# A change to a kernel

A Trainium2 kernel in raw Bass. Each change is traced through the code before it is run; then its result is given, and at the end why.

## The inputs

From the reference program:

~~~python
kernel_name = 'mk_decoder_preln_d2_seqx_r8_7fca3c'
~~~

The reference program's inputs, by name, type and shape:

~~~text
x: float32 [4, 256, 128]
ctx_1024: float32 [4, 256, 128]
mask_BxS2_ik0: int32 [4, 256]
L0_attn_wq: float32 [128, 128]
L0_attn_wk: float32 [128, 128]
L0_attn_wv: float32 [128, 128]
L0_xattn_Wq: float32 [128, 128]
L0_xattn_Wk: float32 [128, 128]
L0_xattn_Wv: float32 [128, 128]
L0_xattn_Wo: float32 [128, 128]
L0_xattn_W_bias: float32 [256, 256]
L0_ffn_w_gate: float32 [8, 128]
L0_ffn_w_in: float32 [8, 512, 128]
L0_ffn_w_out: float32 [8, 128, 512]
L1_attn_Wq: float32 [128, 128]
L1_attn_bq: float32 [128]
L1_attn_Wk: float32 [128, 128]
L1_attn_bk: float32 [128]
L1_attn_Wv: float32 [128, 128]
L1_attn_bv: float32 [128]
L1_attn_Wo: float32 [128, 128]
L1_attn_bo: float32 [128]
L1_xattn_WQ: float32 [128, 128]
L1_xattn_WK: float32 [128, 128]
L1_xattn_WV: float32 [128, 128]
L1_xattn_WO: float32 [128, 128]
L1_ffn_Wg: float32 [4, 128, 4]
L1_ffn_bg: float32 [4, 4]
L1_ffn_W1: float32 [4, 128, 512]
L1_ffn_b1: float32 [4, 512]
L1_ffn_W2: float32 [4, 512, 128]
L1_ffn_b2: float32 [4, 128]
~~~

## The kernel

This version passes the check below. Parts that the changes do not touch are left out, as marked.

~~~python
import concourse.bass as bass
from concourse import mybir
from contextlib import ExitStack
B, T, D = 4, 256, 128
H, DH = 16, 8
P = 128
NT = B * T // P
TPB = T // P
HALF = B * T // 2
HPG = 4
G = H // HPG
QUAD = P // HPG
MAXROW = 3 * DH
E0, F0 = 8, 512
E1, F1, R1 = 4, 512, 4
FC = F1 // P
FIRST_BANKS = (6, 7, 4, 5)
LN_EPS, Z_EPS = 1e-5, 1e-6
class OwnOrder:
    def __init__(self, engine, semaphore):
        self.engine, self.semaphore, self.base, self.n = engine, semaphore, 0, 0
# ... lines 22 to 24 left out
    def wait(self):
        self.engine.wait_ge(self.semaphore, self.base + self.n)
# ... lines 27 to 29 left out
    def loop(self, i, per):
        self.outer, self.per = self.base + self.n, per
        self.base, self.n = i * per + self.outer, 0
    def end(self, count):
        assert self.n == self.per, self.n
        self.base, self.n = self.outer + count * self.per, 0
def decoder_kernel(nc, w, out):
    f32, f32r, bf16 = mybir.dt.float32, mybir.dt.float32r, mybir.dt.bfloat16
    ALU, ACT, AX = mybir.AluOpType, mybir.ActivationFunctionType, mybir.AxisListType
    ds = bass.ds
    ctx = ExitStack()
    with ctx:
        def sb(name, shape, dt=f32):
            return ctx.enter_context(nc.sbuf_tensor(name, shape, dt))
        def sem(name):
# ... lines 45 to 52 stand in the diff
        first_row = sb("first_row", [P, P])
        diag = sb("diag", [P, P])
        diag_h = sb("diag_h", [P, H])
        tie0 = sb("tie0", [P, E0, E0])
        tie1 = sb("tie1", [P, E1, E1])
        wgate0 = sb("wgate0", [P, E0])
        wi0 = sb("wi0", [P, E0, F0 // P, D])
        wo0 = sb("wo0", [P, E0, F0 // P, D])
        wqkv1 = sb("wqkv1", [P, 3, D])
        bqkv1 = sb("bqkv1", [P, 3, D])
# ... lines 63 to 70 left out
        selr = sb("selr", [P, 2, G, 2, P], f32r)
        mean_w = sb("mean_w", [P, P])
        halfs = sb("halfs", [P, NT])
        v1_tok = sb("v1_tok", [P, NT, D])
        k1hi = sb("k1hi", [P, B * T], f32r)
        k1lo = sb("k1lo", [P, B * T], f32r)
        maskf = sb("maskf", [P, NT])
        early = ExitStack()
        def sb_early(name, shape, dt=f32):
            return early.enter_context(nc.sbuf_tensor(name, shape, dt))
        rope = sb_early("rope", [P, 2, T])
        w0 = sb_early("w0", [P, 5, D])
        ctxT = sb_early("ctxT", [P, B * T])
        wctx = sb_early("wctx", [P, 4, D])
        wx0 = sb_early("wx0", [P, 2, D])
        wbiasT = sb_early("wbiasT", [P, TPB, T])
        expbT = sb_early("expbT", [P, TPB, T])
        ek = sb_early("ek", [P, TPB, B, D])
        ekv = sb_early("ekv", [P, TPB, B, D])
        v_tok = sb_early("v_tok", [P, NT, D])
        early.close()
        w1hi = sb("w1hi", [P, E1, F1], f32r)
        w1lo = sb("w1lo", [P, E1, F1], f32r)
        w2hi = sb("w2hi", [P, E1, FC, D], f32r)
        w2lo = sb("w2lo", [P, E1, FC, D], f32r)
# ... lines 96 to 102 left out
        xnT = sb("xnT", [P, B * T])
        big = sb("big", [P, 8192])
        bigr = sb("bigr", [P, 8192], f32r)
        ps = ctx.enter_context(nc.psum_tensor("ps", [P, 8, 512], f32))
        w1f = wo0[:, 0:E1, :, :].rearrange("p e c d -> p e (c d)")
        w2f = wi0[:, 0:E1, :, :]
        sel = big[:, 4096:6144].rearrange("p (a g i m) -> p a g i m", a=2, g=G, i=2)
# ... lines 110 to 115 left out
        qk = sb("qk", [P, G, 2, T], f32r)
        km = bigr[:, 4096:8192].rearrange("p (h t) -> p h t", h=H)
        vaug = sb("vaug", [P, TPB, H, QUAD])
        nmax = sb("nmax", [P, TPB, G, P])
        prob = big[:, 0:4096].rearrange("p (s n) -> p s n", s=8)
        oT = big[:, 6144:7168].rearrange("p (g t) -> p g t", g=G)
# ... lines 122 to 138 left out
        AT = 2 * (D + H)
# ... lines 140 to 160 left out
        rs = sb("rs", [P, TPB, H])
        S = {}
        def s(name):
            if name not in S:
                S[name] = sem(name)
            return S[name]
        LAYERS = ("at0", "xa0", "ff0", "at1", "xa1", "ff1")
# ... lines 168 to 177 left out
        def place(t):
            return TPB - 1 - t
# ... lines 180 to 184 left out
        def pipelined(slot, beside={}, early={}):
            for b in range(B + 1):
                for k in range(H):
# ... lines 188 to 192 left out
        def lagging(k, b, lag):
            h = k - lag
            b, h = (b, h) if h >= 0 else (b - 1, h + H)
            return (b, h) if 0 <= b < B else None
        @block.sync
        def _(sp):
            def load(name, dst, src):
                sp.dma_start(dst, src).then_inc(s("ld_" + name), 16)
            load("x", x[:, :, :], w["x"].rearrange("(n p) d -> p n d", p=P))
            load("w0", w0[:, :, :], w["w0"])
            load("rope", rope[:, :, :], w["rope"])
            load("sel", sel, w["sel"])
            load("sel", one_row[:, :], w["one_row"])
            load("xa0", wx0[:, :, :], w["wx0"])
            load("xa0", wbiasT[:, :, :], w["wbiasT"])
            load("gate0", wgate0[:, :], w["wgate0"])
            load("gate0", tie0[:, :, :], w["tie0"].partition_broadcast(P))
            load("at1", wqkv1[:, :, :], w["wqkv1"])
            load("at1", bqkv1[:, :, :], w["bqkv1"].partition_broadcast(P))
            load("at1", wo1[:, :], w["wo1"])
            load("at1", bo1[:, :], w["bo1"].partition_broadcast(P))
            load("at1", sincos[:, :, :], w["sincos"])
            load("at1", diag[:, :], w["diag"])
# ... lines 216 to 223 stand in the diff
            load("ff1", b1[:, :, :], w["b1"])
            load("ff1", b2[:, :], w["b2"])
            load("ff1", tie1[:, :, :], w["tie1"].partition_broadcast(P))
            load("ff1", sel_e[:, :, :], w["sel_e"])
            load("ff0", wi0[:, :, :, :], w["wi0"])
            load("ff0", wo0[:, :, :, :], w["wo0"])
            def padded_keys(L):
                for n in range(B * G):
                    g = n % G
                    sp.wait_ge(s(L + "_stkev"), n + 1)
                    for j in range(HPG):
                        rows = slice(QUAD * j, QUAD * j + QUAD)
                        sp.dma_start(km[rows, HPG * g + j, :].bitcast(f32), qk[rows, g, 1, :].bitcast(f32)
                                     ).then_inc(s(L + "_km%d" % g), 16)
            sp.wait_ge(s("const"), 6)
            padded_keys("at0")
            sp.wait_ge(s("we_pe"), E0)
            load("w1", w1f, w["w1"])
            load("w1", w2f, w["w2"])
            padded_keys("xa1")
            rows = out.rearrange("(n p) d -> p n d", p=P)
            for hf in range(2):
                n = slice(4 * hf, 4 * hf + 4)
                sp.wait_ge(s("final"), hf + 1)
                sp.dma_start(rows[:, n, :], x[:, n, :]).then_inc(s("stored"), 16)
            sp.wait_ge(s("stored"), 32)
        @block.gpsimd
        def _(pool):
# ... lines 252 to 254 left out
            pool.memset(mean_w[:, :], 1.0 / T).then_inc(s("const"), 1)
            pool.memset(nmax[:, :, :, :], 0.0).then_inc(s("const"), 1)
            pool.memset(vaug[:, :, :, :], 0.0).then_inc(s("const"), 1)
            pool.memset(km[:, :, :].bitcast(f32), 0.0).then_inc(s("const"), 1)
            pool.wait_ge(s("const"), 5)
            pool.memset(vaug[:, :, :, DH:DH + 1], 1.0).then_inc(s("const"), 1)
            pool.wait_ge(s("const"), 6)
            pool.memset(cwT[:, :, :].bitcast(f32), 0.0).then_inc(s("ff1_zero"), 1)
            pool.memset(sel_er[:, :, :].bitcast(f32), 0.0).then_inc(s("ff1_zero"), 1)
            pool.memset(first_row[:, :], 0.0).then_inc(s("at1_row"), 1)
            pool.wait_ge(s("at1_row"), 1)
            pool.memset(first_row[0:1, :], 1.0).then_inc(s("at1_row"), 1)
            def rstds(L, hf):
                n = slice(4 * hf, 4 * hf + 4)
# ... lines 269 to 282 stand in the diff
                pool.wait_ge(s("at0_rot"), 4 + 2 * (n + 1))
                pool.tensor_tensor(rot1[1][:, a, :], rot1[1][:, a, :], rot2[1][:, a, :], ALU.add).then_inc(s("at0_sum1"), 1)
            pool.wait_ge(s("ctx_mx"), 1)
            for k in range(TPB):
                pool.tensor_tensor(ek[:, k, :, :], ek[:, k, :, :],
                                   ctx_max[:, 2, k:k + 1, :].broadcast_to([P, B, D]), ALU.subtract).then_inc(s("ctx_kd"), 1)
            pool.wait_ge(s("ld_xa0"), 32)
            pool.tensor_tensor(expbT[:, :, :], wbiasT[:, :, :], wbiasT[:, :, :], ALU.subtract).then_inc(s("ctx_kd"), 1)
            for n, a in enumerate((1, 0)):
                pool.wait_ge(s("at0_hi"), 2 + n + 1)
# ... lines 293 to 299 stand in the diff
                c = slice(hf * HALF, hf * HALF + HALF)
                pool.wait_ge(s("xa0_rec"), hf + 1)
                pool.wait_ge(s("xa0_dne"), 2 * hf + 2)
                pool.tensor_tensor(ratio[:, c], ratio[:, c], weights[:, c], ALU.mult).then_inc(s("xa0_rat"), 1)
            for hf in range(2):
                rstds("xa0", hf)
# ... lines 306 to 318 stand in the diff
                pool.tensor_tensor(prod[:, n % 2, 0:4, :], prod[:, n % 2, 0:4, :], prod[:, n % 2, 4:8, :], ALU.add
                                   ).then_inc(s("ff0_ps"), 1)
            for hf in range(2):
                rstds("at1", hf)
            pool.wait_ge(s("ld_at1"), 8 * 16)
            for i in range(2):
                pool.tensor_copy(rv[:, i, :, 2 * D:2 * D + 2], sincos[:, :, :]).then_inc(s("at1_rvc"), 1)
            pool.wait_ge(s("ln_xn"), ln("at1", NT) + NT)
            pool.tensor_tensor(x[:, :, :], x[:, :, :], bo1[:, :].unsqueeze(1).broadcast_to([P, NT, D]), ALU.add
# ... lines 328 to 334 stand in the diff
            def round_(r):
                for u in range(2 * E1):
                    U, hf = 2 * E1 * r + u, u // E1
                    c = slice(hf * HALF, hf * HALF + HALF)
                    pool.wait_ge(s("ff1_cmb"), 2 + U + 1)
                    pool.wait_ge(s("ff1_pad"), 2 + U)
                    pool.tensor_tensor(cur[:, c], cur[:, c], yw[:, u % 2, :], ALU.add).then_inc(s("ff1_pad"), 1)
            with pool.Fori(0, R1) as r:
                round_(r)
        @block.scalar
        def _(act):
            for L in ("at0", "xa1"):
                act.sem_inc(s(L + "_exp"), 2)
# ... lines 348 to 357 left out
            def context(tiles):
                for n in tiles:
# ... lines 360 to 363 left out
                    act.activation(v1_tok[:, n, :], ps[:, 4 + n % 2, 2 * D:3 * D], ACT.Copy).then_inc(s("ctx_ev"), 1)
            def evacuate_stack(L, b, g, bank=6):
                act.wait_ge(s(L + "_stk"), G * b + g + 1)
                act.activation(qk[:, g, :, :], ps[:, bank, :].rearrange("p (a t) -> p a t", a=2),
                               ACT.Identity, bias=one_row[:, :]).then_inc(s(L + "_stkev"), 1)
            def evacuate_first_stacks(L):
                for g in range(G):
# ... lines 371 to 377 left out
            for hf in range(2):
                evacuate_xnT("at0", hf)
            for hf in range(2):
                act.wait_ge(s("at0_v"), hf + 1)
                act.activation(v_tok[:, 4 * hf:4 * hf + 4, :], ps[:, 6 + hf, :].rearrange("p (n d) -> p n d", d=D),
# ... lines 383 to 385 left out
            evacuate_first_stacks("at0")
# ... lines 387 to 397 left out
            def attention(L, causal, early={}):
                def slot(k, b):
                    if stack := stacked(STACKED_SLOTS, k, b):
                        evacuate_stack(L, *stack)
                    if b == B and not causal and k == AFT_SLOT + 1:
                        evacuate_aft_sums(0)
                    if head := lagging(k, b, 7):
                        bb, h = head
                        act.wait_ge(s(L + "_s"), H * bb + h + 1)
                        if h % HPG == 0:
                            act.wait_ge(s(L + "_pv"), G + G * bb + h // HPG - 1)
                        c = slice(P if causal else 0, TPB * T)
                        act.activation(prob[:, h % 8, c], ps[:, 2 + h % 2, c], ACT.Exp, scale=DH ** -0.5
                                       ).then_inc(s(L + "_exp"), 1)
                    if k in (1, 9) and b >= 1:
                        gg = k // 8
                        act.wait_ge(s(L + "_pv"), G + G * (b - 1) + 2 * gg + 2)
                        act.activation(oT[:, 2 * gg:2 * gg + 2, :], ps[:, 4, :].rearrange("p (g t) -> p g t", g=2),
                                       ACT.Copy).then_inc(s(L + "_oT"), 1)
                    if causal and k == 14 and b >= 1:
# ... lines 418 to 420 left out
                pipelined(slot, {9: lambda: evacuate_xnT("ff1", 0, 1)} if causal else {}, early)
            attention("at0", False)
# ... lines 423 to 440 left out
            def rounded_weights(experts):
                for e in experts:
                    act.activation(w1hi[:, e, :], w1f[:, e, :], ACT.Copy)
                    act.activation(w2hi[:, e, :, :], w2f[:, e, :, :], ACT.Copy).then_inc(s("w1_hi"), 1)
# ... lines 445 to 516 left out
            evacuate_xnT("xa1", 0, 6)
            rounded_queries(0, 0)
            evacuate_first_stacks("xa1")
            attention("xa1", True, {4: lambda: evacuate_xnT("xa1", 1, 7), 6: lambda: rounded_queries(1, 7)})
# ... lines 521 to 562 left out
        def _(dve):
            own = OwnOrder(dve, s("dve_own"))
            v = nc.vector
            for L in ("at0", "xa1"):
                dve.sem_inc(s(L + "_red"), 2)
                dve.sem_inc(s(L + "_mrg"), 1)
# ... lines 569 to 580 left out
            def ln_normalise(L, hf):
                dve.wait_ge(s("ln_rstd"), ln(L, 2) + hf + 1)
                for n in range(4 * hf, 4 * hf + 4):
                    v.tensor_scalar(xn[:, n, :], x[:, n, :], mv[:, n, 0:1], rstd[:, n:n + 1], ALU.subtract, ALU.mult
                                    ).then_inc(s("ln_xn"), 1)
            dve.wait_ge(s("ld_x"), 16)
            ln_stats("at0", 0)
            ln_stats("at0", 1)
            ln_normalise("at0", 0)
            ln_normalise("at0", 1)
# ... lines 591 to 593 left out
            def rotate(hf, n, a):
                for part_, dst in enumerate((rot1[hf], rot2[hf])):
                    dve.wait_ge(s("at0_qk"), 4 * hf + 2 * n + part_ + 1)
                    v.tensor_tensor(dst[:, a, :].rearrange("p (b t) -> p b t", b=2),
                                    ps[:, 2 * a + part_, :].rearrange("p (b t) -> p b t", b=2),
                                    rope[:, part_:part_ + 1, :].broadcast_to([P, 2, T]), ALU.mult
                                    ).then_inc(s("at0_rot"), 1)
            def rotated_sum(n, a):
                dve.wait_ge(s("at0_rot"), 2 * (n + 1))
                v.tensor_tensor(rot1[0][:, a, :], rot1[0][:, a, :], rot2[0][:, a, :], ALU.add).then_inc(s("at0_sum"), 1)
            def rotated_rest(n, a):
                dve.wait_ge(s("at0_hi"), n + 1)
                v.tensor_tensor(qlo[:, a, 0:HALF], rot1[0][:, a, :], qhi[:, a, 0:HALF].bitcast(f32), ALU.subtract
# ... lines 607 to 624 left out
            def attention(L, causal, next_layer, beside={}, early={}):
                def slot(k, b):
                    p = b - 1
                    if b == B and k == AFT_SLOT:
                        dve.wait_ge(s(L + "_res"), TPB + 2 * TPB)
                        ln_stats(next_layer, 0)
                    if b == B and not causal and k == AFT_SLOT + 1:
                        reciprocal_weights(0)
                    if b == B and k == AFT_SLOT + 1:
                        ln_normalise(next_layer, 0)
                    if b < B:
# ... lines 636 to 649 stand in the diff
                    if causal and k == 15 and p >= 0:
                        dve.wait_ge(s(L + "_wo"), p + 1)
                        xb = x[:, ds(TPB * p, TPB), :]
                        v.tensor_tensor(xb, xb, ps[:, 7, 0:TPB * D].rearrange("p (t d) -> p t d", t=TPB), ALU.add
                                        ).then_inc(s(L + "_res"), TPB)
                def outputs(b, t):
                        dve.wait_ge(s(L + "_o"), TPB * b + t + 1)
                        o = ps[:, 7, :].rearrange("p (h c) -> p h c", c=QUAD)
                        v.reciprocal(rs[:, t, :].unsqueeze(2), o[:, :, DH:DH + 1]).then_inc(s(L + "_rs"), 1)
                        dve.wait_ge(s(L + "_rs"), TPB * b + t + 1)
                        on = v.tensor_tensor(oN[:, t, :].rearrange("p (h d) -> p h d", d=DH), o[:, :, 0:DH],
                                             rs[:, t, :].unsqueeze(2).broadcast_to([P, H, DH]), ALU.mult)
                        if causal:
                            on.then_inc(s(L + "_on1"), 1)
                            dve.wait_ge(s(L + "_on1"), TPB * b + t + 1)
                            v.tensor_tensor(odif[:, t:t + 1, :], vmean[:, ds(b, 1), :], oN[:, t:t + 1, :],
                                            ALU.subtract).then_inc(s(L + "_odif"), 1)
                            dve.wait_ge(s(L + "_odif"), TPB * b + t + 1)
                            v.scalar_tensor_tensor(oN[:, t, :], odif[:, t, :], maskf[:, ds(TPB * b + t, 1)],
                                                   oN[:, t, :], ALU.mult, ALU.add).then_inc(s(L + "_on"), 1)
                        else:
                            on.then_inc(s(L + "_on"), 1)
                            dve.wait_ge(s(L + "_on"), 1 + TPB * b + t + 1)
                            xb = x[:, ds(TPB * b + t, 1), :]
                            v.tensor_tensor(xb, xb, oN[:, t:t + 1, :], ALU.add).then_inc(s(L + "_res"), 1)
# ... lines 675 to 677 left out
            attention("at0", False, "xa0")
# ... lines 679 to 681 left out
            for hf in range(2):
# ... lines 683 to 685 left out
                v.scalar_tensor_tensor(yT[:, c], gate_q[:, c], 1.0, ratio[:, c], ALU.add, ALU.mult
                                       ).then_inc(s("xa0_y"), 1)
            for hf in range(2):
                dve.wait_ge(s("xa0_o"), hf + 1)
                xb = x[:, 4 * hf:4 * hf + 4, :]
                v.tensor_tensor(xb, xb, ps[:, hf, :].rearrange("p (n d) -> p n d", d=D), ALU.add
# ... lines 692 to 694 left out
            def gates_before(lps, bias, tie, n, E):
# ... lines 696 to 699 left out
                else:
                    own.step(v.tensor_tensor(lv3, lps, bias, ALU.add))
# ... lines 702 to 708 left out
                own.step(v.tensor_tensor(gt4, gt4, eq4, ALU.add))
                own.step(v.tensor_reduce(rank[:, 0:m], gt[:, 0:m * E].rearrange("p (m f) -> p m f", f=E), AX.X, ALU.add))
                own.step(v.tensor_scalar(selh[:, 0:m], rank[:, 0:m], 2.0, 0.5, ALU.is_lt, ALU.mult))
                own.step(v.tensor_tensor(lsel[:, 0:m], selh[:, 0:m], lv, ALU.mult))
                own.step(v.tensor_reduce(half_sum[:, 0:n], lsel[:, 0:m].rearrange("p (n e) -> p n e", e=E), AX.X, ALU.add))
                return v.tensor_tensor(dif[:, 0:m].rearrange("p (n e) -> p n e", e=E), lv3,
                                       half_sum[:, 0:n].unsqueeze(2).broadcast_to([P, n, E]), ALU.subtract)
# ... lines 716 to 722 left out
            v.scalar_tensor_tensor(cw[:, :], dif[:, :], 1.0, selh[:, :], ALU.add, ALU.mult).then_inc(s("ff0_cw"), 1)
            dve.wait_ge(s("ff0_cw"), 1)
            for n in range(NT + 1):
# ... lines 726 to 730 left out
                if n >= 1:
                    m = n - 1
                    dve.wait_ge(s("ff0_ps"), m + 1)
                    v.tensor_reduce(yT[:, m * D:m * D + D], prod[:, m % 2, 0:4, :].rearrange("p e d -> p d e"), AX.X, ALU.add
                                    ).then_inc(s("ff0_red"), 1)
                    dve.wait_ge(s("ff0_red"), m + 1)
                    own.mark(v.tensor_tensor(x[:, m, :], x[:, m, :], yT[:, m * D:m * D + D], ALU.add))
                    if m == NT // 2:
                        ln_stats("at1", 0)
            def k1_rest():
                for hf in range(2):
                    c = slice(hf * HALF, hf * HALF + HALF)
                    dve.wait_ge(s("ctx_hi"), hf + 1)
                    v.tensor_tensor(k1lo[:, c], ps[:, 6 + hf, :], k1hi[:, c].bitcast(f32), ALU.subtract
# ... lines 745 to 750 left out
            def project(b):
# ... lines 752 to 755 left out
                heads = ps[:, 0, :].rearrange("p (t g d) -> p t g d", t=TPB, d=DH)
                own.step(v.tensor_reduce(mxq[:, i, 0:TPB, :], heads, AX.X, ALU.max))
                v.tensor_tensor(qk1[:, i, :, :].rearrange("p t (g d) -> p t g d", d=DH), heads,
                                mxq[:, i, 0:TPB, :].unsqueeze(3).broadcast_to([P, TPB, 2 * H, DH]),
                                ALU.subtract).then_inc(s("at1_sub"), 1)
            def normalise(b):
                i = b % 2
                dve.wait_ge(s("at1_ex"), b + 1)
                heads = qk1[:, i, :, :].rearrange("p t (g d) -> p t g d", d=DH)
                sums = sumq[:, i, 0:TPB, :]
                own.step(v.tensor_reduce(sums, heads, AX.X, ALU.add))
                own.step(v.reciprocal(sums, sums))
                v.tensor_tensor(heads, heads, sums.unsqueeze(3).broadcast_to([P, TPB, 2 * H, DH]), ALU.mult
                                ).then_inc(s("at1_nrm"), 1)
            def blocks(b):
                if b >= 1:
                    dve.wait_ge(s("at1_out"), b)
                for a in range(2):
# ... lines 774 to 777 left out
                    last = v.tensor_tensor(halves[:, :, D:D + H],
                                           ps[:, KV + a, 2 * D:2 * D + 2].unsqueeze(2).broadcast_to([P, 2, H]),
                                           diag_h[:, :].unsqueeze(1).broadcast_to([P, 2, H]), ALU.mult)
                last.then_inc(s("at1_bd"), 1)
            def outputs(b):
# ... lines 783 to 786 left out
                own.step(v.tensor_scalar(den[:, :, :, :], both[:, :, :, D:D + H], Z_EPS, None, ALU.max))
                own.step(v.reciprocal(den[:, :, :, :], den[:, :, :, :]))
                for t in range(TPB):
                    own.mark(v.tensor_tensor(att2[:, t, :, :].rearrange("p a (h d) -> p a h d", d=DH),
                                             both[:, t, :, 0:D].rearrange("p a (h d) -> p a h d", d=DH),
                                             den[:, t, :, :].unsqueeze(3).broadcast_to([P, 2, H, DH]), ALU.mult))
                own.wait()
                v.tensor_tensor(att[:, b % 2, :, :], att2[:, :, 0, :], att2[:, :, 1, :], ALU.add).then_inc(s("at1_att"), 1)
# ... lines 795 to 798 left out
            blocks(0)
# ... lines 800 to 802 left out
            blocks(1)
# ... lines 804 to 806 left out
            blocks(2)
            outputs(2)
            blocks(3)
            outputs(3)
            dve.wait_ge(s("at1_bo"), 1)
            for hf in range(2):
                dve.wait_ge(s("at1_wo"), hf + 1)
                xb = x[:, 4 * hf:4 * hf + 4, :]
                own.mark(v.tensor_tensor(xb, xb, ps[:, KV + hf, :].rearrange("p (n d) -> p n d", d=D), ALU.add))
                ln_stats("xa1", hf)
            def queries_rest(hf, bank):
                c = slice(hf * HALF, hf * HALF + HALF)
                dve.wait_ge(s("xa1_hi"), hf + 1)
# ... lines 820 to 831 stand in the diff
            def split_cur(hf):
                c = slice(hf * HALF, hf * HALF + HALF)
                own.step(v.tensor_copy(xhi[:, c], cur[:, c]))
                v.tensor_tensor(xlo[:, c], cur[:, c], xhi[:, c].bitcast(f32), ALU.subtract).then_inc(s("ff1_xs"), 1)
            def gate_a(Hf, r, bank=7):
                dve.wait_ge(s("ff1_lg"), Hf + 1)
                gates_before(ps[:, bank, 0:4 * E1].rearrange("p (n e) -> p n e", e=E1),
                             bg1[:, ds(r, 1), :].broadcast_to([P, 4, E1]), tie1[:, :, :], 4, E1
                             ).then_inc(s("ff1_dif"), 1)
            def first_gates():
# ... lines 842 to 844 left out
            attention("xa1", True, "ff1", {12: first_gates},
                      {1: lambda: ln_normalise("xa1", 1), 6: lambda: queries_rest(1, 7), 8: constants})
            def gate_b(Hf):
                m = 4 * E1
                dve.wait_ge(s("ff1_th"), Hf + 1)
                own.step(v.scalar_tensor_tensor(cw[:, 0:m], dif[:, 0:m], 1.0, selh[:, 0:m], ALU.add, ALU.mult))
# ... lines 851 to 853 left out
                v.tensor_tensor(cwhl[:, :, E1:2 * E1], c3, r3.bitcast(f32), ALU.subtract).then_inc(s("ff1_cwd"), 1)
            def split_gelus(U, u):
                for c in range(FC):
# ... lines 857 to 860 left out
                    v.tensor_tensor(glo[:, u % 2, c, :], ps[:, c, :], ghi[:, u % 2, c, :].bitcast(f32), ALU.subtract
                                    ).then_inc(s("ff1_glo"), 1)
            def combine(U, u):
# ... lines 864 to 866 left out
                v.scalar_tensor_tensor(yw[:, u % 2, :], ps[:, 4 + u % 2, :], b2[:, u % E1:u % E1 + 1], cwb[:, u, :],
                                       ALU.add, ALU.mult).then_inc(s("ff1_cmb"), 1)
            def add_experts(hf):
                dve.wait_ge(s("fin_T"), hf + 1)
                xb = x[:, 4 * hf:4 * hf + 4, :]
                v.tensor_tensor(xb, xb, ps[:, hf, :].rearrange("p (n d) -> p n d", d=D), ALU.add).then_inc(s("final"), 1)
# ... lines 873 to 907 left out
        def _(pe):
            for L in ("at0", "xa1"):
                pe.sem_inc(s(L + "_pv"), G)
# ... lines 911 to 932 left out
            for hf in range(2):
                transpose_xn("at0", hf)
            pe.wait_ge(s("ld_w0"), 16)
            pe.wait_ge(s("ln_xnT"), ln("at0", 2) + 1)
            rotary_projections(0)
            for hf in range(2):
                pe.wait_ge(s("ln_xnT"), ln("at0", 2) + hf + 1)
# ... lines 940 to 946 left out
            def attention(L, causal, k_hi, k_lo, half_ready, before_first, aft_sums=None, beside={}, early={}):
                sides = ((qhi[:, 0, :], qlo[:, 0, :]), (k_hi, k_lo))
                def stack_side(b, g, side, bank, rows):
                    c, o = slice(b * T, b * T + T), ps[:, bank, side * T:side * T + T]
                    pe.matmul(o, selr[rows, side, g, 0, :], sides[side][0][rows, c], start=True, stop=False)
                    return pe.matmul(o, selr[rows, side, g, 1, :], sides[side][1][rows, c], start=False, stop=True)
                def first_stacks():
                    pe.wait_ge(*half_ready[0])
                    for g in range(G):
                        rows = slice(QUAD * g, QUAD * g + QUAD)
                        stack_side(0, g, 0, FIRST_BANKS[g], rows)
                        stack_side(0, g, 1, FIRST_BANKS[g], rows).then_inc(s(L + "_stk"), 1)
                def stack_queries(b, g):
                    if g == 0 and b * T % HALF == 0:
                        pe.wait_ge(*half_ready[b * T // HALF])
                    pe.wait_ge(s(L + "_stkev"), G * b + g)
                    stack_side(b, g, 0, 6, slice(0, P))
                def stack_keys(b, g):
                    stack_side(b, g, 1, 6, slice(0, P)).then_inc(s(L + "_stk"), 1)
                def max_scores(b, h):
                    g, rows, keys = h // HPG, slice(0, P), km[:, h, :]
                    if b == 0 and g < 2:
                        rows = slice(QUAD * (h % HPG), QUAD * (h % HPG) + QUAD)
                        keys = qk[rows, g, 1, :]
                        pe.wait_ge(s(L + "_stkev"), g + 1)
                    elif h % HPG == 0:
                        pe.wait_ge(s(L + "_km%d" % g), 16 * HPG * (b + 1))
# ... lines 974 to 981 stand in the diff
                        if b == 0:
                            pe.wait_ge(s(L + "_km%d" % (h // HPG)), 16 * HPG)
                        pe.wait_ge(s(L + "_mrg"), 1 + G * b + h // HPG + 1)
                    pe.wait_ge(s(L + "_exp"), H * b + h + 1)
# ... lines 986 to 1019 stand in the diff
                    pe.wait_ge(s(L + "_red"), 2 + H * b + HPG * g + HPG)
                    pe.wait_ge(s(L + "_mrg"), G * b + g + 1)
                    for t in range(TPB):
                        last = pe.transpose(ps[:, 5, t * P:t * P + P], nmax[:, place(t), g, :], ident[:, :])
                    last.then_inc(s(L + "_t"), 1)
                def values(b, g):
# ... lines 1026 to 1032 stand in the diff
                            first = P if causal and t else 0
                            last = pe.matmul(ps[QUAD * j:QUAD * j + QUAD, 4, (g % 2) * T + first:(g % 2) * T + T],
                                             vaug[:, t, h, :], prob[:, h % 8, place(t) * T + first:place(t) * T + T],
                                             start=(t == 0), stop=(t == TPB - 1))
                    last.then_inc(s(L + "_pv"), 1)
                def token_rows(b, t):
                    if t == 0:
                        pe.wait_ge(s(L + "_oT"), 1 + 2 * b + 2)
                        if causal:
                            pe.wait_ge(s(L + "_res"), TPB + TPB * b)
                    pe.wait_ge(s(L + "_on"), TPB * b + t + 1)
                    for g in range(G):
# ... lines 1045 to 1058 left out
                def slot(k, b):
                    if aft_sums and b == B and k == AFT_SLOT:
                        pe.wait_ge(s(L + "_red"), 2 + H * B)
# ... lines 1062 to 1067 left out
                    if k % HPG == 1 and (group := lagging(k, b, 5)):
                        transposed_maxima(group[0], group[1] // HPG)
                    if k % HPG == 0 and (group := lagging(k, b, 12)):
                        values(group[0], group[1] // HPG)
                    if k in (11, 12) and b >= 1:
                        token_rows(b - 1, k - 11)
                    if causal and k in (14, 15) and b >= 1:
# ... lines 1075 to 1078 left out
            def aft_sums(hf):
                pe.wait_ge(s("ctx_ek"), 2)
                pe.wait_ge(s("ctx_ekv"), 1)
                for a, src in enumerate((ek, ekv)):
                    for bl in range(2):
                        for t in range(TPB):
                            last = pe.matmul(ps[:, 2 * hf + a, bl * T:bl * T + T], src[:, t, 2 * hf + bl, :],
# ... lines 1086 to 1089 left out
            attention("at0", False, qhi[:, 1, :], qlo[:, 1, :], ((s("at0_lo"), 2), (s("at0_lo1"), 2)),
# ... lines 1091 to 1123 left out
            for b in range(B):
                for k in range(TPB):
                    last = pe.matmul(ps[:, 5, b * D:b * D + D], mean_w[:, :], v1_tok[:, TPB * b + k, :],
# ... lines 1127 to 1164 left out
            def turned_queries(b, a):
# ... lines 1166 to 1169 left out
                rows = (qk1, qk1c)[a]
                for t in range(TPB):
                    last = pe.matmul(ps[:, QT + a, t * 2 * P:(t + 1) * 2 * P], rows[:, b % 2, t, 0:D], turn[:, t, :, :],
                                     start=True, stop=True)
                last.then_inc(s("at1_qT"), 1)
            def keys_values(b, a):
                if b >= 1:
                    pe.wait_ge(s("at1_bd"), b)
                rows = (qk1, qk1c)[a]
                for t in range(TPB):
                    last = pe.matmul(ps[:, KV + a, 0:2 * D + 2], rows[:, b % 2, t, D:2 * D], rv[:, b % 2, t, :],
# ... lines 1181 to 1191 left out
            def attend(b):
# ... lines 1193 to 1198 left out
                for t in range(TPB):
                    for a in range(2):
                        for z in range(2):
                            last = pe.matmul(ps[:, OUT + t, a * (D + H):(a + 1) * (D + H)], qT[:, b % 2, a, t, z, :],
                                             bd[:, a, z * (D + H):(z + 1) * (D + H)], start=(z == 0), stop=(z == 1))
# ... lines 1204 to 1220 left out
                plain_side(b)
                attend(b - 1)
                complement_side(b)
            feature_rows(B - 2)
            attend(B - 1)
            feature_rows(B - 1)
            pe.wait_ge(s("at1_aTe"), B)
            for hf in range(2):
                for n in range(4):
                    r = 4 * hf + n
# ... lines 1231 to 1237 stand in the diff
                          ).then_inc(s("xa1_q"), 1)
            transpose_xn("xa1", 0, 6)
            query_projection(0, 0)
            cur = xnT
            def logits(Hf, hf, r, bank=7):
                pe.wait_ge(s("ff1_ctev"), Hf + 1)
                for n in range(4):
                    tile = 4 * hf + n
                    last = pe.matmul(ps[:, bank, n * E1:n * E1 + E1], cur[:, tile * P:tile * P + P],
                                     wg1[:, ds(r, 1), :], start=True, stop=True)
# ... lines 1248 to 1257 left out
            def late_tokens():
                pe.wait_ge(s("xa1_stkev"), G)
                transpose_xn("xa1", 1, 7)
            attention("xa1", True, k1hi[:, :], k1lo[:, :], ((s("xa1_lo"), 1), (s("xa1_lo"), 2)), lambda: None,
                      beside={8: lambda: transpose_xn("ff1", 0, 1), 11: first_logits},
                      early={3: late_tokens, 5: lambda: query_projection(1, 7)})
            pe.wait_ge(s("w1_lo"), 2 * E1)
            def up(U, u):
# ... lines 1266 to 1268 left out
                for k in range(FC):
                    pe.wait_ge(s("ff1_glo"), FC * U + k + 1)
                    f = slice(k * P, k * P + P)
                    pe.matmul(ps[:, k, :], w1hi[:, e, f], xhi[:, c], start=True, stop=False)
                    pe.matmul(ps[:, k, :], w1lo[:, e, f], xhi[:, c], start=False, stop=False)
                    pe.matmul(ps[:, k, :], w1hi[:, e, f], xlo[:, c], start=False, stop=True).then_inc(s("ff1_up"), 1)
# ... lines 1275 to 1279 left out
            def down(U, u):
# ... lines 1281 to 1283 left out
                for k in range(FC):
                    pe.wait_ge(s("ff1_glo"), 4 + FC * U + k + 1)
                    pe.matmul(o, w2hi[:, e, k, :], ghi[:, u % 2, k, :], start=(k == 0), stop=False)
                    pe.matmul(o, w2lo[:, e, k, :], ghi[:, u % 2, k, :], start=False, stop=False)
                    last = pe.matmul(o, w2hi[:, e, k, :], glo[:, u % 2, k, :], start=False, stop=(k == FC - 1))
# ... lines 1289 to 1333 left out
def shape_constants():
    import numpy as np
    f = np.float32
    c = {"ident": np.eye(P, dtype=f)}
    inv_freq = (f(1.0) / f(10000.0) ** (np.arange(0, DH, 2, dtype=f) / f(DH))).astype(f)
    angle = np.outer(np.arange(T, dtype=f), inv_freq).astype(f)
    pair = (np.arange(D) % DH) // 2
    sign = np.where(np.arange(D) % 2 == 0, -1, 1).astype(f)
    c["rope"] = np.ascontiguousarray(np.stack([np.cos(angle)[:, pair].T, np.sin(angle)[:, pair].T * sign[:, None]], 1)).astype(f)
    sel = np.zeros((P, 2, G, 2, P), f)
    for g in range(G):
        for j in range(HPG):
            for d in range(DH):
                src = (HPG * g + j) * DH + d
                for side, parts in enumerate(((0, 1, 0), (0, 0, 1))):
                    for copy, part in enumerate(parts):
                        sel[src, side, g, part, QUAD * j + DH * copy + d] = 1
# ... lines 1351 to 1359 stand in the diff
    head = np.arange(D) // DH
    c["diag"] = (head[:, None] == head[None, :]).astype(f)
    c["diag_h"] = (head[:, None] == np.arange(H)[None, :]).astype(f)
    for n, E in (("tie0", E0), ("tie1", E1)):
        c[n] = (np.arange(E)[None, :] < np.arange(E)[:, None]).astype(f)
    c["sel_e"] = np.ascontiguousarray(np.broadcast_to(
        (np.arange(2 * E1)[:, None] % E1 == np.arange(E1)[None, :])[:, :, None], (2 * E1, E1, P))).astype(f)
    return c
def laid_out(a):
    import numpy as np
    T_ = lambda m: np.ascontiguousarray(np.asarray(m).T)
    swap = np.arange(D) ^ 1
    w = {
        "x": np.asarray(a["x"]).reshape(B * T, D),
        "ctxT": T_(np.asarray(a["ctx_1024"]).reshape(B * T, D)),
        "w0": np.stack([T_(a["L0_attn_wq"]), T_(np.asarray(a["L0_attn_wq"])[swap]), T_(a["L0_attn_wk"]),
                        T_(np.asarray(a["L0_attn_wk"])[swap]), T_(a["L0_attn_wv"])], 1),
        "wctx": np.stack([T_(a["L0_xattn_Wk"]), T_(a["L0_xattn_Wv"]), np.asarray(a["L1_xattn_WV"]),
                          np.asarray(a["L1_xattn_WK"])], 1),
        "wx0": np.stack([T_(a["L0_xattn_Wq"]), T_(a["L0_xattn_Wo"])], 1),
        "wbiasT": T_(a["L0_xattn_W_bias"]).reshape(TPB, P, T).transpose(1, 0, 2),
# ... lines 1381 to 1383 left out
        "wqkv1": np.stack([np.asarray(a["L1_attn_W" + n]) for n in "qkv"], 1),
        "bqkv1": np.stack([np.asarray(a["L1_attn_b" + n]) for n in "qkv"], 0),
        "wo1": np.asarray(a["L1_attn_Wo"]),
        "bo1": np.asarray(a["L1_attn_bo"]),
        "wx1": np.stack([np.asarray(a["L1_xattn_WQ"]), np.asarray(a["L1_xattn_WO"])], 1),
        "mask": np.asarray(a["mask_BxS2_ik0"]).reshape(NT, P).T,
# ... lines 1390 to 1398 left out
def kernel(**inputs):
# ... lines 1400 to 1404 left out
    w = {n[3:]: nc.dram_tensor(n, m.shape, mybir.dt.from_np(m.dtype), kind="ExternalInput").ap() for n, m in arrays.items()}
    out = nc.dram_tensor("out", (B * T, D), mybir.dt.float32, kind="ExternalOutput").ap()
    decoder_kernel(nc, w, out)
    r = run_bass_kernel_spmd(nc, [arrays], core_ids=[0])
    return np.asarray(r.results[0]["out"]).reshape(B, T, D)
~~~

## The check

Each version is built for the chip and then run in the instruction-level simulator with its race detector on. The run must end, and the outputs must be finite and agree with the reference within bounds. A version can fail by a data race, a semaphore race, a deadlock, NaN or inf, wrong values, a read of memory that it has not written, or a refusal by the build. The simulator fills memory that was never written with NaN and refuses most reads of bytes that still belong to an earlier tile. The race detector takes semaphore waits and drains, with what follows from them, as order. Queue order serves between TensorE's matmuls and transposes, except in the row-tile case below; on another engine it does not order a compute instruction's write after an earlier compute instruction's read, whatever the distance. It also counts as data races, when nothing orders them, two engines on one PSUM bank and 32-partition quadrant, reads included; two matmuls from different row tiles of one tiling mode into one bank and quadrant; and two Pool instructions in which different Q7 cores both read or both write the same 16 partitions, the cores being counted from each operand's start partition. A wait on an engine's compute instruction covers its earlier compute instructions. Most reads of SBUF or PSUM bytes last written under another tensor's name are refused, padding included.

## Change 1, to the kernel above

~~~diff
--- before.py
+++ after.py
@@ -45,8 +45,8 @@
             return ctx.enter_context(nc.semaphore(name))
         x = sb("x", [P, NT, D])
         ident = sb("ident", [P, P])
-        identb = sb("identb", [P, P], bf16)
-        trib = sb("trib", [P, TPB + 1, P], bf16)
+        later = sb("later", [P, TPB, P])
+        masked = sb("masked", [P, 2, TPB + 1, P])
         one_row = sb("one_row", [P, 1])
         sincos = sb("sincos", [P, TPB, 2])
         turn = sb("turn", [P, TPB, 2, P])
@@ -216,8 +216,7 @@
             load("at1", diag_h[:, :], w["diag_h"])
             load("at1", turn[:, :, :, :], w["turn"])
             load("xa1", wx1[:, :, :], w["wx1"])
-            load("xa1", trib[:, :, :], w["tri"])
-            load("xa1", identb[:, :], w["identb"])
+            load("xa1", later[:, :, :], w["later"])
             load("xa1", mask_i[:, :], w["mask"])
             load("ff1", wg1[:, :, :], w["wg1"])
             load("ff1", bg1[:, :, :], w["bg1"].partition_broadcast(P))
@@ -269,14 +268,11 @@
                 pool.wait_ge(s("ln_mv"), ln(L, NT) + 4 * hf + 4)
                 own.step(pool.tensor_scalar(vare[:, n], mv[:, n, 1], LN_EPS, None, ALU.add))
                 pool.tensor_tensor(rstd[:, n], vare[:, n], halfs[:, n], ALU.pow).then_inc(s("ln_rstd"), 1)
-            def attention_values(L, vals, after=lambda b: None):
-                for b in range(B):
-                    for g in range(G):
-                        pool.wait_ge(s(L + "_pv"), G * b + g + 1)
-                        pool.tensor_copy(vaug[:, :, HPG * g:HPG * g + HPG, 0:DH],
-                                         vals[:, ds(TPB * b, TPB), HPG * DH * g:HPG * DH * (g + 1)]
-                                         .rearrange("p k (h d) -> p k h d", d=DH)).then_inc(s(L + "_vaug"), 1)
-                    after(b)
+            def head_values(L, vals, b, g):
+                pool.wait_ge(s(L + "_pv"), G * b + g + 1)
+                pool.tensor_copy(vaug[:, :, HPG * g:HPG * g + HPG, 0:DH],
+                                 vals[:, ds(TPB * b, TPB), HPG * DH * g:HPG * DH * (g + 1)]
+                                 .rearrange("p k (h d) -> p k h d", d=DH)).then_inc(s(L + "_vaug"), 1)
             for hf in range(2):
                 rstds("at0", hf)
             for n, a in enumerate((1, 0)):
@@ -293,7 +289,9 @@
                 pool.tensor_tensor(qlo[:, a, HALF:2 * HALF], rot1[1][:, a, :], qhi[:, a, HALF:2 * HALF].bitcast(f32),
                                    ALU.subtract).then_inc(s("at0_lo1"), 1)
             pool.wait_ge(s("at0_vev"), 2)
-            attention_values("at0", v_tok)
+            for b in range(B):
+                for g in range(G):
+                    head_values("at0", v_tok, b, g)
             pool.wait_ge(s("ctx_ek"), 1)
             pool.tensor_tensor(ekv[:, :, :, :], ek[:, :, :, :], ekv[:, :, :, :], ALU.mult).then_inc(s("ctx_ekv"), 1)
             def ratios(hf):
@@ -306,13 +304,16 @@
                 ratios(hf)
             for hf in range(2):
                 rstds("ff0", hf)
-            def weights_rest(e):
+            def weights_rest(e, side):
                 pool.wait_ge(s("w1_hi"), e + 1)
-                pool.tensor_tensor(w1lo[:, e, :], w1f[:, e, :], w1hi[:, e, :].bitcast(f32), ALU.subtract
-                                   ).then_inc(s("w1_lo"), 1)
-                pool.tensor_tensor(w2lo[:, e, :, :], w2f[:, e, :, :], w2hi[:, e, :, :].bitcast(f32), ALU.subtract
-                                   ).then_inc(s("w1_lo"), 1)
-            weights_rest(0)
+                if side == 0:
+                    pool.tensor_tensor(w1lo[:, e, :], w1f[:, e, :], w1hi[:, e, :].bitcast(f32), ALU.subtract
+                                       ).then_inc(s("w1_lo"), 1)
+                else:
+                    pool.tensor_tensor(w2lo[:, e, :, :], w2f[:, e, :, :], w2hi[:, e, :, :].bitcast(f32), ALU.subtract
+                                       ).then_inc(s("w1_lo"), 1)
+            weights_rest(0, 0)
+            weights_rest(0, 1)
             for n in range(NT):
                 pool.wait_ge(s("ff0_pa"), n + 1)
                 pool.wait_ge(s("ff0_pd"), n + 1)
@@ -328,7 +329,21 @@
                                ).then_inc(s("at1_bo"), 1)
             for hf in range(2):
                 rstds("xa1", hf)
-            attention_values("xa1", v1_tok, lambda b: weights_rest(b + 1) if b + 1 < E1 else None)
+            def masked_probabilities(b, h):
+                pool.wait_ge(s("xa1_exp"), 2 + H * b + h + 1)
+                blocks = prob[:, h % 8, P:P + TPB * P].rearrange("p (t q) -> p t q", t=TPB)
+                pool.affine_select(blocks, blocks, [[0, TPB], [1, P]], ALU.is_ge, 0.0, base=0, channel_multiplier=-1
+                                   ).then_inc(s("xa1_sel"), 1)
+            for b in range(B + 1):
+                for k in range(H):
+                    if k % HPG == 1 and b < B:
+                        head_values("xa1", v1_tok, b, k // HPG)
+                    if k == 3 and b + 1 < E1:
+                        weights_rest(b + 1, 0)
+                    if k == 11 and b + 1 < E1:
+                        weights_rest(b + 1, 1)
+                    if head := lagging(k, b, 7):
+                        masked_probabilities(*head)
             for hf in range(2):
                 rstds("ff1", hf)
             cur = xnT
@@ -636,14 +651,25 @@
                         dve.wait_ge(s(L + "_mx"), H * b + k + 1)
                         g, j = k // HPG, k % HPG
                         col = QUAD * j + MAXROW
-                        v.tensor_reduce(nmax[:, :, g, col:col + 1],
-                                        ps[:, k % 2, :].rearrange("p (t k) -> p t k", t=TPB), AX.X, ALU.max,
-                                        negate=True).then_inc(s(L + "_red"), 1)
+                        if causal:
+                            dve.wait_ge(s(L + "_red"), H * b + k + 1)
+                            for t in range(TPB):
+                                at, n = place(t) * T, (t + 1) * P
+                                last = v.tensor_tensor_reduce(
+                                    masked[:, k % 2, 0:2, :] if t else masked[:, k % 2, 2:3, :],
+                                    ps[:, k % 2, at:at + n].rearrange("p (c q) -> p c q", q=P),
+                                    later[:, TPB - 1 - t:TPB, :], 1.0, -3.0e38, ALU.add, ALU.max,
+                                    nmax[:, place(t), g, col:col + 1])
+                            last.then_inc(s(L + "_red"), 1)
+                        else:
+                            v.tensor_reduce(nmax[:, :, g, col:col + 1],
+                                            ps[:, k % 2, :].rearrange("p (t k) -> p t k", t=TPB), AX.X, ALU.max,
+                                            negate=True).then_inc(s(L + "_red"), 1)
                     if k % HPG == 1 and (group := lagging(k, b, 5)):
                         bb, g = group[0], group[1] // HPG
                         dve.wait_ge(s(L + "_t"), G * bb + g + 1)
-                        v.tensor_tensor(qk[:, g, 0, :], ps[:, 5, 0:T], qk[:, g, 0, :].bitcast(f32), ALU.add
-                                        ).then_inc(s(L + "_mrg"), 1)
+                        v.tensor_tensor(qk[:, g, 0, :], qk[:, g, 0, :].bitcast(f32), ps[:, 5, 0:T],
+                                        ALU.subtract if causal else ALU.add).then_inc(s(L + "_mrg"), 1)
                     if k in (11, 12) and p >= 0:
                         t = k - 11
                         outputs(p, t)
@@ -820,12 +846,12 @@
                 v.tensor_tensor(qlo[:, 0, c], ps[:, bank, :], qhi[:, 0, c].bitcast(f32), ALU.subtract
                                 ).then_inc(s("xa1_lo"), 1)
             def constants():
-                dve.wait_ge(s("ld_xa1"), 64)
                 dve.wait_ge(s("ld_ff1"), 6 * 16)
                 dve.wait_ge(s("ff1_zero"), 2)
                 own.mark(v.tensor_copy(sel_er[0:2 * E1, :, :], sel_e[:, :, :]))
                 own.mark(v.tensor_scalar(maskf[:, :], mask_i[:, :], 0, None, ALU.not_equal))
                 own.wait()
+            dve.wait_ge(s("ld_xa1"), 48)
             ln_normalise("xa1", 0)
             queries_rest(0, 0)
             cur = xnT
@@ -974,8 +1000,9 @@
                     pe.wait_ge(s(L + "_red"), H * b + h + 1)
                     for t in range(TPB):
                         at = place(t) * T
-                        last = pe.matmul(ps[:, h % 2, at:at + T], qk[rows, g, 0, t * P:t * P + P], keys,
-                                         start=(t == 0 or not causal), stop=not causal)
+                        seen = (t + 1) * P if causal else T
+                        last = pe.matmul(ps[:, h % 2, at:at + seen], qk[rows, g, 0, t * P:t * P + P], keys[:, 0:seen],
+                                         start=True, stop=True)
                     return last
                 def exp_scores(b, h):
                     if h % HPG == 0:
@@ -986,34 +1013,14 @@
                     for t in range(TPB):
                         at, first = place(t) * T, P if causal and t else 0
                         last = pe.matmul(ps[:, 2 + h % 2, at + first:at + T], km[:, h, t * P:t * P + P],
-                                         qk[:, h // HPG, 0, first:T], start=(t == 0 or not causal), stop=not causal)
-                    return last
-                def max_masks(h):
-                    for t in range(TPB):
-                        at = place(t) * T
-                        last = pe.matmul(ps[:, h % 2, at + t * P:at + T], identb[:, :], trib[:, 0:TPB - t, :],
-                                         start=False, stop=(t == TPB - 1))
-                    return last
-                def exp_masks(h):
-                    for t in range(TPB):
-                        at = place(t) * T
-                        last = pe.matmul(ps[:, 2 + h % 2, at + t * P:at + t * P + P], identb[:, :],
-                                         trib[:, TPB, :], start=False, stop=(t == TPB - 1))
+                                         qk[:, h // HPG, 0, first:T], start=True, stop=True)
                     return last
                 def scores(k, b):
                     head = lagging(k, b, 7)
                     if b < B:
-                        new = max_scores(b, k)
+                        max_scores(b, k).then_inc(s(L + "_mx"), 1)
                     if head:
-                        old = exp_scores(*head)
-                    if causal and b < B:
-                        new = max_masks(k)
-                    if causal and head:
-                        old = exp_masks(head[1])
-                    if b < B:
-                        new.then_inc(s(L + "_mx"), 1)
-                    if head:
-                        old.then_inc(s(L + "_s"), 1)
+                        exp_scores(*head).then_inc(s(L + "_s"), 1)
                 def transposed_maxima(b, g):
                     if b == 0 and g == 0:
                         pe.wait_ge(s(L + "_stkev"), G)
@@ -1026,7 +1033,10 @@
                     pe.wait_ge(s(L + "_vaug"), G * b + g + 1)
                     if g % 2 == 0:
                         pe.wait_ge(s(L + "_oT"), TPB * b + g // 2 + 1)
-                    pe.wait_ge(s(L + "_exp"), 2 + H * b + HPG * g + HPG)
+                    if causal:
+                        pe.wait_ge(s("xa1_sel"), H * b + HPG * g + HPG)
+                    else:
+                        pe.wait_ge(s(L + "_exp"), 2 + H * b + HPG * g + HPG)
                     for t in range(TPB):
                         for j in range(HPG):
                             h = HPG * g + j
@@ -1231,7 +1241,7 @@
                     last = pe.matmul(ps[:, KV + hf, n * D:n * D + D], attT[:, r * P:r * P + P], wo1[:, :],
                                      start=True, stop=True)
                 last.then_inc(s("at1_wo"), 1)
-            pe.wait_ge(s("ld_xa1"), 64)
+            pe.wait_ge(s("ld_xa1"), 48)
             def query_projection(hf, bank):
                 pe.wait_ge(s("ln_xnT"), ln("xa1", 2) + hf + 1)
                 pe.matmul(ps[:, bank, :], wx1[:, 0, :], xnT[:, hf * HALF:hf * HALF + HALF], start=True, stop=True
@@ -1351,9 +1361,7 @@
     c["sel"] = sel
     c["one_row"] = (np.arange(P) % QUAD == MAXROW).astype(f).reshape(P, 1)
     row, col = np.arange(P)[:, None], np.arange(P)[None, :]
-    later_key, earlier_query = np.where(col > row, -1e9, 0), np.where(row > col, -1e9, 0)
-    c["tri"] = np.stack([later_key, np.full((P, P), -1e9), earlier_query], 1).astype(np.dtype("bfloat16"))
-    c["identb"] = np.eye(P, dtype=np.dtype("bfloat16"))
+    c["later"] = np.stack([np.zeros((P, P)), np.where(col > row, -1e9, 0)], 1).astype(f)
     idx = (f(np.pi / 2) * np.arange(1, T + 1, dtype=f) / f(T)).astype(f)
     c["sincos"] = np.ascontiguousarray(np.stack([np.sin(idx), np.cos(idx)], 1).reshape(TPB, P, 2).transpose(1, 0, 2)).astype(f)
     c["turn"] = np.ascontiguousarray(np.eye(P, dtype=f)[:, None, None, :] * c["sincos"][:, :, :, None]).astype(f)
~~~

### Trace

1. The diff in order.
 - SBUF: `identb` and `trib` go; `later` [P,2,P] and `masked` [P,2,3,P] come, both f32.
 - Loads on `ld_xa1`: four become three.
 - Pool: `attention_values` becomes `head_values` per group; `weights_rest` gets a side.
 - Pool in xa1: a slot loop with `masked_probabilities`, an in-place `affine_select` on `prob`, semaphore `xa1_sel`.
 - DVE: causal maxima through `tensor_tensor_reduce` into `masked` and `nmax`; the merge subtracts when causal.
 - DVE: the `ld_xa1` wait moves ahead of the attention and becomes 48.
 - PE: max scores cover only seen keys, the mask matmuls go, and `values` waits on `xa1_sel`; `ld_xa1` 48.
 - Host: `later` replaces `tri` and `identb`.

2. Space and loads. Removed: 256 + 768 = 1024 bytes per partition. Added: 1024 + 3072 = 4096. The growth is 3 KiB and the total cannot be formed from the printed lines. `ld_xa1` now receives `wx1`, `later` and `mask_i`, 3 x 16 = 48; both printed waits ask 48. Is `later` landed before its first read? The DVE wait stands before `ln_normalise("xa1", 0)`, ahead of `attention("xa1", ...)`. It is, and `mask_i` in `constants` is covered too.

3. Max scores. `place(0)`=1, `place(1)`=0. Query block t=0 writes columns 256:384 with keys 0:128; t=1 writes 0:256 with keys 0:256. Does the second `start=True` harm the first? It clears written-bits over the bank but no data, as the Trainium skill's PSUM page says, and nothing accumulates afterwards. Columns 384:512 stay unwritten; does DVE read them? It reads `at:at+n` with n=(t+1)*128, so 256:384 and 0:256. No.

4. Mask values. For t=0, in1 is `later[:, 1:2]`, -1e9 where key col > query row. For t=1 it is `later[:, 0:2]`: zeros for keys 0 to 127, triangle for 128 to 255. Shapes are [P,1,128] and [P,2,128] on in0, in1 and out alike. One input is PSUM and the other SBUF, and all start at partition 0, so neither the two-PSUM-input rule nor the quadrant hazard applies. The accumulator goes to `nmax[:, place(t), g, col]`, the place the old reduction filled and the transpose reads.

5. Sign. Query and key rows at MAXROW start at 1 from `one_row`, so the maximum is m+1. The old code stored -(m+1) and added; the new one stores m+1 and subtracts, leaving -m. The other nmax columns are zero, and at0 keeps `negate` with add. at0 left negative values in `nmax`; all four columns of a group are rewritten before `transposed_maxima` waits `_red` at 2+16b+4g+4. Values agree.

6. `masked` reuse. Head i waits `_red` >= i+1 with 2 preset, so i-1 increments have come and heads 0 to i-2 are finished. Head 0 passes with 2, head 1 passes with 2, and head 2 needs 3, met by head 0. The same slot was last written by i-2, so that write is ordered. Within a head the parts 2:3 and 0:2 are disjoint, and the increment on the t=1 instruction covers t=0. A `nmax` column is rewritten one b later: group g's merge on DVE has waited `_t` at slot 4g+5, ahead of the rewrite at slot 4g of the next b (group 3: slot 1 against slot 12).

7. PSUM banks. Max bank h%2: PE waits `_red` >= H*b+h+1, so DVE has left head h-2. Exp bank 2+h%2: PE waits `_exp` in the same form. For b=0 and g<2, head h uses row tile 32*(h%4), and the other row tile's write of h-2 was already consumed before that wait passed. The removed masks carried the `_mx` and `_s` increments; they now sit on the last score matmul of each kind. Order holds.

8. Exp and select. Exp scores write 256:512 for keys 0 to 127, and 128:256 for keys 128 to 255 with queries 128 to 255. ACT reads 128:512, all written. The select takes columns 128:384 as two blocks: 128:256 is the diagonal of t=1 and 256:384 the diagonal of t=0. The condition is q - p >= 0, with partition as key and q as query; a later key gets 0.0. `values` reads 128:256 and 256:512, where queries 128 to 255 against keys 0 to 127 need no mask. Could exp of an unmasked later key overflow? That needs a scaled excess above about 88 with DH=8 and scale 0.354. Unlikely for normalised inputs.

9. Orders on `prob`. Pool waits `xa1_exp` >= 2+i+1, head i done. PE waits `xa1_sel` >= 16b+4g+4, with no preset and one increment per head. ACT rewrites slots of group G' only when `_pv` shows group G'-2 consumed, which follows its selects. Pool's overlap with ACT is therefore closed through PE. All Pool operands start at partition 0, so cores keep their own partitions, and GpSimd touches SBUF only.

10. Can Pool's in-order queue lock up? `head_values(b,g)` at slot 4g+1 waits `_pv` >= 4b+g+1, that is `values(b-1,g)`. For g=3, b=1: slot 13 needs values(0,3) at PE slot 8, which needs the select of head 15 at Pool slot 6 of the same b. Earlier, so it moves. `values(b,g)` at 4g+12 needs select 4g+3 at Pool slot 4g+10. For b=0, `_pv` is preset to 4, so the first copies pass.

11. The tail. Pool now reaches `rstds("ff1", 0)` only after select (3,15) at slot 6 of b=4. DVE's `ln_normalise("ff1", 0)` at AFT_SLOT+1 waits for it. Select (3,15) needs exp, hence the merge of group 3 on DVE at slot 1. A cycle would need AFT_SLOT = 0; its value is left out. PE takes the transposes at slot 8, which leaves room for a later slot, and the printed lines show no cycle.

12. Weights. Expert 0 gives 2 increments and b=0,1,2 give 6 more, total 8 = 2*E1, PE's wait. The call sites of `rounded_weights` are left out, but the printed ACT attention slots contain none that would hold back slot 3.

13. Weighing. Masks, signs, columns and counts agree. The riskiest new access is the in-place select on `prob`, closed by `xa1_sel` before `values` and `_pv` before the next exp. What remains is the unseen AFT_SLOT and the builder's acceptance of the two new instructions. The forecast is that the version passes.

Verdict before the run: it passes the check (chance of passing: 79 in 100).

### Result

The version passed the check. It also gave the right result on a Trainium2 chip.

## Why change 1 passed

A near version failed with a data race:

~~~text
RaceCondition: Single-core race (core 0)
WRITE(masked) without proper synchronization with prior op WRITE(masked) which is DVE instruction #339, but this WRITE is only synchronized with DVE instructions through #338.
Prior Instruction I-2230 : DVE TENSOR_TENSOR_REDUCE_ADD_MAX wait:S[xa1_mx]>=1 out=[dt.float32@masked_set+256:[[384, 128], [1, 128]], dt.float32@nmax_set+536:[[1024, 128], [1, 1]]] in=[dt.float32@ps_set+256:[[4096, 128], [1, 128]], dt.float32@later_set+128:[[256, 128], [1, 128]], -300000000000000000000000000000000000000, 1] isa_opcode=174 verify=True op_name=TENSOR_TENSOR_REDUCE_ADD_MAX rd1_en=True subdim=0 shape=CustomDveShape.TTSS imm2=0.0 row=1 perf_max=0 stateful=False 
[cut]
~~~

From that version to this one:

~~~diff
--- before.py
+++ after.py
@@ -47,5 +47,5 @@
         ident = sb("ident", [P, P])
         later = sb("later", [P, TPB, P])
-        masked = sb("masked", [P, TPB + 1, P])
+        masked = sb("masked", [P, 2, TPB + 1, P])
         one_row = sb("one_row", [P, 1])
         sincos = sb("sincos", [P, TPB, 2])
@@ -653,8 +653,9 @@
                         col = QUAD * j + MAXROW
                         if causal:
+                            dve.wait_ge(s(L + "_red"), H * b + k + 1)
                             for t in range(TPB):
                                 at, n = place(t) * T, (t + 1) * P
                                 last = v.tensor_tensor_reduce(
-                                    masked[:, 0:2, :] if t else masked[:, 2:3, :],
+                                    masked[:, k % 2, 0:2, :] if t else masked[:, k % 2, 2:3, :],
                                     ps[:, k % 2, at:at + n].rearrange("p (c q) -> p c q", q=P),
                                     later[:, TPB - 1 - t:TPB, :], 1.0, -3.0e38, ALU.add, ALU.max,
~~~

The easiest place to break is the scratch output `masked`. Every causal head writes it through `tensor_tensor_reduce`, nobody reads it, and two DVE instructions without a wait that covers the earlier one, or an explicit drain, between them are not ordered for the race detector.

Two things protect it: `masked` has two slots, picked by `k % 2`, and `dve.wait_ge(s(L + "_red"), H * b + k + 1)` stands before the pair of writes. With 2 preset, that wait at head i needs i-1 increments, so heads 0 to i-2 are finished, and head i-2 is the last user of the same slot. Inside a head, `2:3` and `0:2` do not overlap.

The near version had one slot and no such wait. Its message names a write of `masked` with output offset 256 and `later_set+128`, which is the t=0 instruction on `masked[:, 2:3, :]`, waiting only for `xa1_mx` >= 1. The later write is cut off; likely it is the next head's t=0 write to the same part. It was synchronised only through DVE instruction #338, while the prior write is #339. The rule, that DVE queue order does not order two writes, comes from the message.

The masked scores stay right because the fill in `affine_select` and the -1e9 in `later` cover the same later keys.

The trace in hindsight. Step 6 decided it: it counted the wait against the preset 2 and the two slots, which is exactly what the near version lacked. Step 9 closes `prob` through `xa1_sel` and `_pv`.

Step 11 rested on the left-out value of AFT_SLOT, and step 12 on the left-out call sites of `rounded_weights`; the pass settles both, and also the space and the builder's acceptance of the new instructions. Step 8's doubt about overflow is settled for the check's inputs only. The final weighing named the select on `prob` as riskiest, while the near version shows `masked` was the tighter place; step 6 had closed it all the same.

To carry over. When a DVE instruction gains a full-size output that nobody reads, treat that scratch as a written buffer: count the slots and find the semaphore wait that completes the last write to the same slot before the next one.
